# A change to a kernel

A Trainium2 kernel in Tile for eight cores. Each change is traced through the code before it is run; then its result is given, and at the end why.

## The reference

~~~python
import numpy as np
import jax
import jax.numpy as jnp
def _softmax(x, axis=-1):
    return jax.nn.softmax(x, axis=axis)
def _gelu(x):
    return jax.nn.gelu(x, approximate=True)
def _silu(x):
    return jax.nn.silu(x)
def _sigmoid(x):
    return jax.nn.sigmoid(x)
def _layernorm(x, axis=-1, eps=1e-05):
    m = jnp.mean(x, axis=axis, keepdims=True)
    v = jnp.var(x, axis=axis, keepdims=True)
    return (x - m) / jnp.sqrt(v + eps)
def _scatter_add(tgt, idx, src, axis=0):
    return tgt.at[idx].add(src)
def _segment_sum(src, seg, n):
    return jax.ops.segment_sum(src, seg, n)
kernel_name = 'mk_seq_postln_d1_jaxref_r4_f1e456'
def setup_float32(seed: int=0):
    np.random.seed(seed)
    _w = jnp.asarray
    def _L0_attn_setup():
        import jax, jax.numpy as jnp
        import numpy as np
        HIDDEN = 256
        HEADS = 16
        key = jax.random.key(0)
        ks = jax.random.split(key, 7)
        s = 1.0 / np.sqrt(HIDDEN)
        return {'x': jax.random.normal(ks[0], (4, 1024, HIDDEN), dtype=jnp.float32), 'Wq': jax.random.uniform(ks[1], (HIDDEN, HIDDEN), jnp.float32, -s, s), 'bq': jax.random.uniform(ks[2], (HIDDEN,), jnp.float32, -s, s), 'Wk': jax.random.uniform(ks[3], (HIDDEN, HIDDEN), jnp.float32, -s, s), 'bk': jax.random.uniform(ks[4], (HIDDEN,), jnp.float32, -s, s), 'Wv': jax.random.uniform(ks[5], (HIDDEN, HIDDEN), jnp.float32, -s, s), 'bv': jax.random.uniform(ks[6], (HIDDEN,), jnp.float32, -s, s)}
    _L0_attn_in = _L0_attn_setup()
    def _L0_ffn_setup():
        import jax, jax.numpy as jnp
        import numpy as np
        BLOCK = 16
        _GRID = jnp.array([0.0, 0.5, 1.0, 1.5, 2.0, 3.0, 4.0, 6.0], dtype=jnp.float32)
        _MID = jnp.array([0.25, 0.75, 1.25, 1.75, 2.5, 3.5, 5.0], dtype=jnp.float32)
        def fp4_quant_dequant(x):
            shape = x.shape
            xb = x.reshape(shape[:-1] + (shape[-1] // BLOCK, BLOCK))
            scale = jnp.max(jnp.abs(xb), axis=-1, keepdims=True) / 6.0
            scale = jnp.maximum(scale, jnp.float32(1e-12))
            xn = xb / scale
            idx = jnp.searchsorted(_MID, jnp.abs(xn))
            q = _GRID[idx] * jnp.sign(xn) * scale
            return q.reshape(shape)
        def fp4_linear(x, w):
            xq = fp4_quant_dequant(x)
            wq = fp4_quant_dequant(w)
            return jnp.einsum('bsk,nk->bsn', xq, wq)
        key = jax.random.key(0)
        k1, k2, k3, k4 = jax.random.split(key, 4)
        H, I = (256, 704)
        x = jax.random.normal(k1, (4, 1024, H), dtype=jnp.float32)
        w_gate = jax.random.normal(k2, (I, H), dtype=jnp.float32) * 0.02
        w_up = jax.random.normal(k3, (I, H), dtype=jnp.float32) * 0.02
        w_down = jax.random.normal(k4, (H, I), dtype=jnp.float32) * 0.02
        return {'x': x, 'w_gate': w_gate, 'w_up': w_up, 'w_down': w_down}
    _L0_ffn_in = _L0_ffn_setup()
    _d = {'L0_attn_x': _L0_attn_in['x'], 'L0_attn_Wq': _L0_attn_in['Wq'], 'L0_attn_bq': _L0_attn_in['bq'], 'L0_attn_Wk': _L0_attn_in['Wk'], 'L0_attn_bk': _L0_attn_in['bk'], 'L0_attn_Wv': _L0_attn_in['Wv'], 'L0_attn_bv': _L0_attn_in['bv'], 'L0_ffn_w_gate': _L0_ffn_in['w_gate'], 'L0_ffn_w_up': _L0_ffn_in['w_up'], 'L0_ffn_w_down': _L0_ffn_in['w_down']}
    _x0 = _d['L0_attn_x']
    _d['L0_attn_x'] = jax.random.normal(jax.random.fold_in(jax.random.key(0), 1), (8, 512, 256), dtype=_x0.dtype)
    del _x0
    return _d
def reference_float32(L0_attn_x, L0_attn_Wq, L0_attn_bq, L0_attn_Wk, L0_attn_bk, L0_attn_Wv, L0_attn_bv, L0_ffn_w_gate, L0_ffn_w_up, L0_ffn_w_down):
    def _L0_attn_ref(x, Wq, bq, Wk, bk, Wv, bv):
        import jax, jax.numpy as jnp
        import numpy as np
        HIDDEN = 256
        HEADS = 16
        batch, len_, hidden = x.shape
        xh = x.reshape(batch, HEADS, len_ // HEADS, hidden)
        q = jnp.einsum('bhcd,ed->bhce', xh, Wq) + bq
        k = jnp.einsum('bhcd,ed->bhce', xh, Wk) + bk
        v = jnp.einsum('bhcd,ed->bhce', xh, Wv) + bv
        score = jax.nn.softmax(jnp.einsum('bhce,bhke->bhck', q, k), axis=-1)
        out = jnp.einsum('bhck,bhke->bhce', score, v)
        return out.reshape(batch, len_, hidden)
    def _L0_ffn_ref(x, w_gate, w_up, w_down):
        import jax, jax.numpy as jnp
        import numpy as np
        BLOCK = 16
        _GRID = jnp.array([0.0, 0.5, 1.0, 1.5, 2.0, 3.0, 4.0, 6.0], dtype=jnp.float32)
        _MID = jnp.array([0.25, 0.75, 1.25, 1.75, 2.5, 3.5, 5.0], dtype=jnp.float32)
        def fp4_quant_dequant(x):
            shape = x.shape
            xb = x.reshape(shape[:-1] + (shape[-1] // BLOCK, BLOCK))
            scale = jnp.max(jnp.abs(xb), axis=-1, keepdims=True) / 6.0
            scale = jnp.maximum(scale, jnp.float32(1e-12))
            xn = xb / scale
            idx = jnp.searchsorted(_MID, jnp.abs(xn))
            q = _GRID[idx] * jnp.sign(xn) * scale
            return q.reshape(shape)
        def fp4_linear(x, w):
            xq = fp4_quant_dequant(x)
            wq = fp4_quant_dequant(w)
            return jnp.einsum('bsk,nk->bsn', xq, wq)
        gate = fp4_linear(x, w_gate)
        y = fp4_linear(x, w_up)
        h = jax.nn.silu(gate) * y
        return fp4_linear(h, w_down)
    x = L0_attn_x
    x = _layernorm(x + _L0_attn_ref(x, L0_attn_Wq, L0_attn_bq, L0_attn_Wk, L0_attn_bk, L0_attn_Wv, L0_attn_bv), axis=-1)
    x = _layernorm(x + _L0_ffn_ref(x, L0_ffn_w_gate, L0_ffn_w_up, L0_ffn_w_down), axis=-1)
    return x
_drawn_inputs = setup_float32
def setup_float32(seed=0):
    import zlib
    import numpy as np
    out = dict(_drawn_inputs(seed))
    spreads = {}
    factors = {}
    for name, (base, spread) in spreads.items():
        noise = np.random.default_rng([zlib.crc32(name.encode()), seed]).standard_normal(out[name].shape)
        drawn = base * np.exp(spread * noise) if base else spread * noise
        out[name] = jnp.asarray(drawn.astype(out[name].dtype))
    for name, factor in factors.items():
        out[name] = (out[name] * factor).astype(out[name].dtype)
    return out
def setup_inputs():
    return {k: jnp.asarray(v).astype(jnp.bfloat16) for k, v in setup_float32(0).items()}
def reference(**inputs):
    out = reference_float32(**{k: v.astype(jnp.float32) for k, v in inputs.items()})
    return jax.tree.map(lambda v: v.astype(jnp.bfloat16), out)
~~~

## The kernel

This version passes the check below.

~~~python
import math
import concourse.bass as bass
from concourse import mybir
from concourse.masks import make_identity
BF = mybir.dt.bfloat16
F32 = mybir.dt.float32
I16 = mybir.dt.int16
ALU = mybir.AluOpType
ACT = mybir.ActivationFunctionType
AX = mybir.AxisListType
PSUM = bass.MemoryType.PSUM
E = mybir.EngineType
PE, DVE, ACTE, POOL = E.PE, E.DVE, E.Activation, E.Pool
CORES = [list(range(8))]
def input_shard_spec():
    return {
        "L0_attn_x": (("core_a", "core_b", "hbm"), None, None),
        "L0_ffn_w_gate": (("core_a", "core_b", "hbm"), None),
        "L0_ffn_w_up": (("core_a", "core_b", "hbm"), None),
        "L0_ffn_w_down": (("core_a", "core_b", "hbm"), None),
    }
def kernel(tc, ins, outs):
    nc = tc.nc
    out = outs[0]
    x = ins["L0_attn_x"]
    wq, wk, wv = ins["L0_attn_Wq"], ins["L0_attn_Wk"], ins["L0_attn_Wv"]
    bq, bv = ins["L0_attn_bq"], ins["L0_attn_bv"]
    wg, wu, wd = ins["L0_ffn_w_gate"], ins["L0_ffn_w_up"], ins["L0_ffn_w_down"]
    V, S, G, T, SY = nc.vector, nc.scalar, nc.gpsimd, nc.tensor, nc.sync
    with nc.allow_low_precision("bf16 activations"), \
            tc.manual_schedule(engines={PE, DVE, ACTE, POOL}), \
            tc.tile_pool(name="sb", bufs=1) as sb, \
            tc.tile_pool(name="wk", bufs=2) as wkp, \
            tc.tile_pool(name="ps", bufs=4, space=PSUM) as psp:
        def psB(shape, dt, name):
            return psp.tile(shape, dt, name=name, tag="B")
        def psA(shape, dt, name):
            return psp.tile(shape, dt, name=name, tag="A", bufs=2)
        xs = sb.tile([128, 4, 256], BF, name="xs")
        wqs = sb.tile([128, 2, 256], BF, name="wqs")
        wks = sb.tile([128, 2, 256], BF, name="wks")
        wvs = sb.tile([128, 2, 256], BF, name="wvs")
        W = sb.tile([128, 608], BF, name="W")
        bqv = sb.tile([128, 2, 2], BF, name="bqv")
        warm = sb.tile([128, 512], BF, name="warm")
        V.memset(warm[:], 0.0)
        V.memset(W[:, 256:608], 0.0)
        SY.dma_start(out=xs[:], in_=x[0].rearrange("(t p) d -> p t d", p=128))
        SY.dma_start(out=wqs[:], in_=wq.rearrange("(c p) d -> p c d", p=128))
        SY.dma_start(out=wks[:], in_=wk.rearrange("(c p) d -> p c d", p=128))
        SY.dma_start(out=W[0:88, 0:256], in_=wg[:, :])
        SY.dma_start(out=W[88:128, 0:256], in_=wu[0:40, :])
        SY.dma_start(out=W[0:48, 256:512], in_=wu[40:88, :])
        for s in range(2):
            SY.dma_start(out=W[64 + 32 * s:96 + 32 * s, 256:608], in_=wd[:, 352 * s:352 * s + 352])
        SY.dma_start(out=bqv[:, 0, :], in_=bq.rearrange("(c p) -> p c", p=128))
        SY.dma_start(out=wvs[:], in_=wv.rearrange("(c p) d -> p c d", p=128))
        SY.dma_start(out=bqv[:, 1, :], in_=bv.rearrange("(c p) -> p c", p=128))
        S.preload_act_table_set("natural_log_exp_and_others")
        ident = sb.tile([128, 128], BF, name="ident")
        make_identity(nc, ident[:])
        eps = sb.tile([128, 1], F32, name="eps")
        V.memset(eps[:], 1e-5)
        ones = sb.tile([1, 128], BF, name="ones")
        V.memset(ones[:], 1.0)
        bmask = sb.tile([128, 4, 32], BF, name="bmask")
        V.memset(bmask[:], 0.0)
        for j in range(4):
            V.memset(bmask[32 * j:32 * j + 32, j, :], 1.0)
        cen = sb.tile([128, 2, 256], BF, name="cen")
        G.memset(cen[:], -1.0 / 256.0)
        for c in range(2):
            G.tensor_scalar(cen[:, c, 128 * c:128 * c + 128], ident[:], 1.0, -1.0 / 256.0, ALU.mult, ALU.add)
        mine = sb.tile([128, 544], BF, name="mine")
        G.memset(mine[:, 352:544], 0.0)
        pwm = psA([128, 512], F32, "pwm")
        for _ in range(6):
            T.matmul(pwm[:], warm[:, 0:128], warm[:], start=True, stop=True)
        xT = sb.tile([128, 2, 512], BF, name="xT")
        pxT = [psB([128, 512], BF, f"pxT{c}") for c in range(2)]
        for c in range(2):
            for t in range(4):
                T.transpose(pxT[c][:, 128 * t:128 * t + 128], xs[:, t, 128 * c:128 * c + 128], ident[:])
        S.copy(xT[:, 0, :], pxT[0][:])
        V.tensor_copy(xT[:, 1, :], pxT[1][:])
        As = sb.tile([128, 2, 256], BF, name="As")
        pA = psB([128, 2, 256], F32, "pA")
        for c in range(2):
            for e in range(2):
                T.matmul(pA[:, c, :], wqs[:, e, 128 * c:128 * c + 128], wks[:, e, :], start=(e == 0), stop=(e == 1))
        S.copy(As[:, 0, :], pA[:, 0, :])
        V.tensor_copy(As[:, 1, :], pA[:, 1, :])
        pT = psA([128, 2, 512], F32, "pT")
        for c in range(2):
            for k in range(2):
                T.matmul(pT[:, c, :], As[:, k, 128 * c:128 * c + 128], xT[:, k, :], start=(k == 0), stop=(k == 1))
        us = sb.tile([128, 2], F32, name="us")
        pu = psB([128, 2], F32, "pu")
        for c in range(2):
            for e in range(2):
                T.matmul(pu[:, c:c + 1], wks[:, e, 128 * c:128 * c + 128], bqv[:, 0, e:e + 1], start=(e == 0), stop=(e == 1))
        V.tensor_copy(us[:], pu[:])
        Ts = sb.tile([128, 2, 512], BF, name="Ts")
        S.activation(Ts[:, 0, :], pT[:, 0, :], ACT.Identity, bias=us[:, 0:1])
        V.tensor_scalar(Ts[:, 1, :], pT[:, 1, :], us[:, 1:2], None, ALU.add)
        pS = psB([128, 4, 32], F32, "pS")
        for t in range(4):
            for j in range(4):
                r = 128 * t + 32 * j
                for c in range(2):
                    T.matmul(pS[32 * j:32 * j + 32, t, :], Ts[:, c, r:r + 32], xT[:, c, r:r + 32],
                             start=(c == 0), stop=(c == 1), tile_position=(0, 32 * j))
        wvT = sb.tile([128, 2, 256], BF, name="wvT")
        pW = psA([128, 2, 256], F32, "pW")
        for c in range(2):
            for e in range(2):
                T.matmul(pW[:, c, :], wvs[:, e, 128 * c:128 * c + 128], cen[:, e, :], start=(e == 0), stop=(e == 1))
        pb = psB([1, 256], F32, "pb")
        for e in range(2):
            T.matmul(pb[:], bqv[:, 1, e:e + 1], cen[:, e, :], start=(e == 0), stop=(e == 1))
        S.copy(wvT[:], pW[:])
        bvc = sb.tile([1, 256], BF, name="bvc")
        S.copy(bvc[:], pb[:])
        def b3(ap, shape):
            return ap.unsqueeze(2).broadcast_to(shape)
        smax = sb.tile([128, 4], F32, name="smax")
        V.tensor_reduce(smax[:], pS[:], AX.X, ALU.max)
        amW = sb.tile([128, 38], F32, name="amW")
        sd = sb.tile([128, 4, 32], F32, name="sd")
        V.tensor_tensor(sd[:], pS[:], b3(smax[:], [128, 4, 32]), ALU.subtract)
        V.tensor_reduce(amW[:], W[:].rearrange("p (k e) -> p k e", e=16), AX.X, ALU.max, apply_absolute_value=True)
        pe = sb.tile([128, 4, 32], F32, name="pe")
        S.activation(pe[:], sd[:], ACT.Exp)
        ssum = sb.tile([128, 4], F32, name="ssum")
        V.tensor_reduce(ssum[:], pe[:], AX.X, ALU.add)
        sW = sb.tile([128, 38, 2], BF, name="sW")
        V.tensor_scalar(sW[:], b3(amW[:], [128, 38, 2]), 1.0 / 3.0, 2e-12, ALU.mult, ALU.max)
        V.reciprocal(ssum[:], ssum[:])
        rW = sb.tile([128, 38], F32, name="rW")
        V.reciprocal(rW[:], sW[:, :, 0])
        pn = sb.tile([128, 4, 32], BF, name="pn")
        V.tensor_tensor(pn[:], pe[:], b3(ssum[:], [128, 4, 32]), ALU.mult)
        vW = sb.tile([128, 8, 76], BF, name="vW")
        pnT = sb.tile([128, 4, 32], BF, name="pnT")
        V.transpose(pnT[:], pn[:])
        V.tensor_tensor(vW[:].rearrange("p e (k h) -> p e k h", h=2), W[:].rearrange("p (k h e) -> p e k h", h=2, e=8),
                        rW[:].unsqueeze(1).unsqueeze(3).broadcast_to([128, 8, 38, 2]), ALU.mult)
        pt = sb.tile([128, 4, 4, 32], BF, name="pt")
        V.tensor_tensor(pt[:], pnT[:].unsqueeze(2).broadcast_to([128, 4, 4, 32]),
                        bmask[:].unsqueeze(1).broadcast_to([128, 4, 4, 32]), ALU.mult)
        mW = sb.tile([128, 8, 76], I16, name="mW")
        def magic(m, v):
            V.tensor_scalar(m, v.bitcast(I16), 0x7FFF, None, ALU.bitwise_and)
            V.tensor_scalar(m, m.bitcast(BF), 0.75, 64.0, ALU.max, ALU.mult)
        magic(mW[:], vW[:])
        V.tensor_tensor(vW[:], vW[:], mW[:], ALU.add)
        V.tensor_tensor(vW[:], vW[:], mW[:], ALU.subtract)
        qA = sb.tile([128, 8, 32], BF, name="qA")
        qB = sb.tile([128, 8, 44], BF, name="qB")
        sWf = sW[:].rearrange("p k h -> p (k h)")
        V.tensor_tensor(qA[:], vW[:, :, 0:32], sWf[:, 0:32].unsqueeze(1).broadcast_to([128, 8, 32]), ALU.mult)
        qU = sb.tile([48, 8, 32], BF, name="qU")
        V.tensor_tensor(qU[:], vW[0:48, :, 32:64], sWf[0:48, 32:64].unsqueeze(1).broadcast_to([48, 8, 32]), ALU.mult)
        V.tensor_tensor(qB[64:128], vW[64:128, :, 32:76], sWf[64:128, 32:76].unsqueeze(1).broadcast_to([64, 8, 44]), ALU.mult)
        Vs = sb.tile([128, 4, 256], BF, name="Vs")
        for h in range(2):
            pV = psA([128, 2, 256], F32, "pV")
            for i in range(2):
                t = 2 * h + i
                for c in range(2):
                    T.matmul(pV[:, i, :], xT[:, c, 128 * t:128 * t + 128], wvT[:, c, :], start=(c == 0), stop=False)
                T.matmul(pV[:, i, :], ones[:], bvc[:], start=False, stop=True)
            S.copy(Vs[:, 2 * h:2 * h + 2, :], pV[:])
        pY = [psB([128, 2, 256], F32, f"pY{h}") for h in range(2)]
        for h in range(2):
            for i in range(2):
                t = 2 * h + i
                for c in range(2):
                    T.matmul(pY[h][:, i, :], xT[:, c, 128 * t:128 * t + 128], cen[:, c, :], start=(c == 0), stop=False)
                T.matmul(pY[h][:, i, :], pt[:, t].rearrange("p j r -> p (j r)"), Vs[:, t, :], start=False, stop=True)
        pG = psA([128, 2, 176], BF, "pG")
        for c in range(2):
            T.transpose(pG[:, c, 0:128], qA[:, 4 * c:4 * c + 4, :].rearrange("p e k -> p (e k)"), ident[:])
            T.transpose(pG[:, c, 128:176], qU[:, 4 * c:4 * c + 4, :].rearrange("p e k -> p (e k)"), ident[:48, :48])
        V.tensor_copy(mine[:, 0:352].rearrange("p (x e b) -> p x e b", x=4, e=8),
                      pG[:].rearrange("p c (w b e) -> p (c w) e b", w=2, e=8))
        pD = psA([128, 3, 64], BF, "pD")
        qBf = qB[64:128].rearrange("p e b -> p (e b)")
        for ch in range(3):
            n = 128 if ch < 2 else 96
            T.transpose(pD[:n, ch, :], qBf[:, 128 * ch:128 * ch + n], ident[64:128, 64:128])
        V.tensor_copy(mine[:, 352:480], pD[:, 0:2, :].rearrange("p a f -> p (a f)"))
        V.tensor_copy(mine[:96, 480:544], pD[:96, 2, :])
        every = sb.tile([128, 8, 544], BF, name="every")
        with tc.collective(replica_groups=CORES, shared_outs=[every[:]], sems=1) as cc:
            (recv,) = cc.sems
            inc = cc.remote_dma_broadcast_einops(every[:], mine[:], remote_sem=recv, repeat="R p f -> S p R f")
            cc.wait_inc(recv, inc, acquire=[every[:]])
        x1 = sb.tile([128, 4, 8, 32], BF, name="x1")
        xq = sb.tile([128, 4, 8, 32], BF, name="xq")
        xqT = sb.tile([128, 2, 512], BF, name="xqT")
        for h in range(2):
            ssq = wkp.tile([128, 2], F32, name="ssq")
            for i in range(2):
                junk = wkp.tile([128, 256], BF, name="junk")
                S.activation(junk[:], pY[h][:, i, :], ACT.Square, accum_out=ssq[:, i:i + 1])
            am = wkp.tile([128, 2, 16], F32, name="amx")
            V.tensor_reduce(am[:], pY[h][:].rearrange("p t (kb e) -> p t kb e", e=16), AX.X, ALU.max, apply_absolute_value=True)
            rstd = wkp.tile([128, 2], F32, name="rstd")
            S.activation(rstd[:], ssq[:], ACT.Ln, scale=1.0 / 256.0, bias=eps[:])
            S.activation(rstd[:], rstd[:], ACT.Exp, scale=-0.5)
            for i in range(2):
                t = 2 * h + i
                S.activation(x1[:, t].rearrange("p e (k h) -> p e k h", h=2),
                             pY[h][:, i, :].rearrange("p (k h e) -> p e k h", e=8, h=2),
                             ACT.Identity, scale=rstd[:, i:i + 1])
            V.tensor_tensor(am[:], am[:], b3(rstd[:], [128, 2, 16]), ALU.mult)
            s = wkp.tile([128, 2, 32], BF, name="sx")
            s2 = s[:].rearrange("p t (k h) -> p (t k) h", h=2)
            V.tensor_scalar(s2, b3(am[:].rearrange("p t k -> p (t k)"), [128, 32, 2]), 1.0 / 3.0, 2e-12, ALU.mult, ALU.max)
            rr = wkp.tile([128, 32], F32, name="rrx")
            V.reciprocal(rr[:], s2[:, :, 0])
            r = wkp.tile([128, 2, 32], BF, name="rx")
            V.tensor_copy(r[:].rearrange("p t (k h) -> p (t k) h", h=2), b3(rr[:], [128, 32, 2]))
            v = wkp.tile([128, 2, 8, 32], BF, name="vx")
            m = wkp.tile([128, 2, 8, 32], I16, name="mx")
            V.tensor_tensor(v[:], x1[:, 2 * h:2 * h + 2], b3(r[:], [128, 2, 8, 32]), ALU.mult)
            magic(m[:], v[:])
            V.tensor_tensor(v[:], v[:], m[:], ALU.add)
            V.tensor_tensor(v[:], v[:], m[:], ALU.subtract)
            V.tensor_tensor(xq[:, 2 * h:2 * h + 2], v[:], b3(s[:], [128, 2, 8, 32]), ALU.mult)
            pq = psB([128, 2, 256], BF, "pq")
            for i in range(2):
                xf = xq[:, 2 * h + i].rearrange("p e k -> p (e k)")
                for c in range(2):
                    T.transpose(pq[:, c, 128 * i:128 * i + 128], xf[:, 128 * c:128 * c + 128], ident[:])
            if h == 0:
                evac0 = pq
            else:
                S.copy(xqT[:, :, 0:256], evac0[:])
                S.preload_act_table_set("silu_and_others")
                S.copy(xqT[:, :, 256:512], pq[:])
        sg, up, hhs = {}, {}, {}
        def gateup(t):
            for w, store in ((0, sg), (1, up)):
                p = psA([128, 2, 512], F32, "pgu")
                for s in range(2):
                    for c in range(2):
                        o = c * 176 + w * 88
                        T.matmul(p[:, s, 0:352], xqT[:, c, 128 * t:128 * t + 128],
                                 every[:, 4 * s:4 * s + 4, o:o + 88].rearrange("p r (e b) -> p e r b", e=8),
                                 start=(c == 0), stop=(c == 1))
                dst = sb.tile([128, 2, 352], BF, name=f"gu{t}{w}")
                if w == 0:
                    S.activation(dst[:], p[:, :, 0:352], ACT.Silu)
                else:
                    S.copy(dst[:], p[:, :, 0:352])
                store[t] = dst
        SH = [128, 2, 8, 44]
        st8 = {}
        def qa(t, mag):
            hh = wkp.tile(SH, BF, name="hh")
            V.tensor_tensor(hh[:].rearrange("p s e b -> p s (e b)"), sg[t][:], up[t][:], ALU.mult)
            am = wkp.tile([128, 2, 22], F32, name="amh")
            V.tensor_reduce(am[:], hh[:].rearrange("p s e (b h) -> p s b h e", h=2), AX.XY, ALU.max, apply_absolute_value=True)
            s = wkp.tile([128, 2, 44], BF, name="sh")
            s2 = s[:].rearrange("p s (b h) -> p (s b) h", h=2)
            V.tensor_scalar(s2, b3(am[:].rearrange("p s b -> p (s b)"), [128, 44, 2]), 1.0 / 3.0, 2e-12, ALU.mult, ALU.max)
            rr = wkp.tile([128, 44], F32, name="rrh")
            V.reciprocal(rr[:], s2[:, :, 0])
            r = wkp.tile([128, 2, 44], BF, name="rh")
            V.tensor_copy(r[:].rearrange("p s (b h) -> p (s b) h", h=2), b3(rr[:], [128, 44, 2]))
            v = wkp.tile(SH, BF, name="vh")
            m = wkp.tile(SH, I16, name="mh")
            V.tensor_tensor(v[:], hh[:], b3(r[:], SH), ALU.mult)
            if mag == "act":
                sq = wkp.tile(SH, BF, name="sqh")
                S.activation(sq[:], v[:], ACT.Square, scale=math.sqrt(64.0 / 3.0))
                G.tensor_scalar(m[:], sq[:], 128.0 / 3.0, 1.0, ALU.add, ALU.mult)
            else:
                magic(m[:], v[:])
            st8[t] = (v, m, s)
        def qb(t, eng):
            v, m, s = st8[t]
            V.tensor_tensor(v[:], v[:], m[:], ALU.add)
            V.tensor_tensor(v[:], v[:], m[:], ALU.subtract)
            hq = wkp.tile(SH, BF, name="hq")
            eng.tensor_tensor(hq[:], v[:], b3(s[:], SH), ALU.mult)
            hhs[t] = hq
        hTs, p2s, mvs = {}, {}, {}
        def ht(t, eng1):
            pH = psB([128, 2, 3, 128], BF, "pH")
            for s in range(2):
                hf = hhs[t][:, s].rearrange("p e b -> p (e b)")
                for ch in range(3):
                    n = 128 if ch < 2 else 96
                    T.transpose(pH[:n, s, ch, :], hf[:, 128 * ch:128 * ch + n], ident[:])
            hT = wkp.tile([128, 2, 3, 128], BF, name="hT")
            if eng1 is S:
                S.copy(hT[:, :, 0:2, :], pH[:, :, 0:2, :])
                S.copy(hT[:96, :, 2, :], pH[:96, :, 2, :])
            else:
                V.tensor_copy(hT[:, 0, 0:2, :], pH[:, 0, 0:2, :])
                S.copy(hT[:, 1, 0:2, :], pH[:, 1, 0:2, :])
                V.tensor_copy(hT[:96, 0, 2, :], pH[:96, 0, 2, :])
                S.copy(hT[:96, 1, 2, :], pH[:96, 1, 2, :])
            hTs[t] = hT
        def down(t):
            p2 = psB([128, 256], F32, "p2")
            T.matmul(p2[:], ident[:], x1[:, t].rearrange("p e k -> p k e"), start=True, stop=False)
            for s in range(2):
                for ch in range(3):
                    n = 128 if ch < 2 else 96
                    o = 352 + ch * 64 + s * 32
                    T.matmul(p2[:], hTs[t][:n, s, ch, :], every[:n, :, o:o + 32], start=False, stop=(s == 1 and ch == 2))
            p2s[t] = p2
        def stats(t):
            st = wkp.tile([128, 6], F32, name="st2")
            V.bn_stats(st[:], p2s[t][:])
            mv = wkp.tile([128, 2], F32, name="mv2", bufs=4)
            V.bn_aggr(mv[:], st[:])
            mvs[t] = mv
        rsts = {}
        def rs(t):
            rstd = wkp.tile([128, 1], F32, name="rstd2", bufs=4)
            S.activation(rstd[:], mvs[t][:, 1:2], ACT.Ln, bias=eps[:])
            S.activation(rstd[:], rstd[:], ACT.Exp, scale=-0.5)
            rsts[t] = rstd
        def send(t):
            ob = wkp.tile([128, 256], BF, name="ob", bufs=4)
            V.tensor_scalar(ob[:], p2s[t][:], mvs[t][:, 0:1], rsts[t][:, 0:1], ALU.subtract, ALU.mult)
            ga = sb.tile([128, 8, 256], BF, name=f"gath{t}")
            with tc.collective(replica_groups=CORES, shared_outs=[ga[:]], sems=1) as cc:
                (recv,) = cc.sems
                inc = cc.remote_dma_broadcast_einops(ga[:], ob[:], remote_sem=recv, repeat="R p f -> S p R f")
                cc.wait_inc(recv, inc, acquire=[ga[:]])
            SY.dma_start(out=out.rearrange("b (t p) d -> t p b d", p=128)[t], in_=ga[:])
        gateup(0)
        gateup(1)
        qa(0, "act")
        gateup(2)
        qa(1, "act")
        qb(0, G)
        gateup(3)
        S.preload_act_table_set("natural_log_exp_and_others")
        ht(0, S)
        down(0)
        qa(2, "act")
        qb(1, G)
        stats(0)
        rs(0)
        ht(1, S)
        down(1)
        qa(3, "dve")
        send(0)
        qb(2, G)
        stats(1)
        rs(1)
        qb(3, V)
        send(1)
        ht(2, S)
        down(2)
        ht(3, V)
        down(3)
        stats(2)
        rs(2)
        send(2)
        stats(3)
        rs(3)
        send(3)
~~~

## The check

Each version is built for the chip and then run in the instruction-level simulator with its race detector on. The run must end, and the outputs must be finite and agree with the reference within bounds. A version can fail by a data race, a semaphore race, a deadlock, NaN or inf, wrong values, a read of memory that it has not written, or a refusal by the build. The simulator fills memory that was never written with NaN and refuses most reads of bytes that still belong to an earlier tile. Tile gives a tile its slot at its first write; tiles of one tag take their slots in the order in which the code first writes them, while other ready work may be reordered; a deadlock over slots is found when the kernel is built.

## Change 1, to the kernel above

~~~diff
--- before.py
+++ after.py
@@ -48,12 +48,12 @@
         SY.dma_start(out=xs[:], in_=x[0].rearrange("(t p) d -> p t d", p=128))
         SY.dma_start(out=wqs[:], in_=wq.rearrange("(c p) d -> p c d", p=128))
         SY.dma_start(out=wks[:], in_=wk.rearrange("(c p) d -> p c d", p=128))
+        SY.dma_start(out=bqv[:, 0, :], in_=bq.rearrange("(c p) -> p c", p=128))
         SY.dma_start(out=W[0:88, 0:256], in_=wg[:, :])
         SY.dma_start(out=W[88:128, 0:256], in_=wu[0:40, :])
         SY.dma_start(out=W[0:48, 256:512], in_=wu[40:88, :])
         for s in range(2):
             SY.dma_start(out=W[64 + 32 * s:96 + 32 * s, 256:608], in_=wd[:, 352 * s:352 * s + 352])
-        SY.dma_start(out=bqv[:, 0, :], in_=bq.rearrange("(c p) -> p c", p=128))
         SY.dma_start(out=wvs[:], in_=wv.rearrange("(c p) d -> p c d", p=128))
         SY.dma_start(out=bqv[:, 1, :], in_=bv.rearrange("(c p) -> p c", p=128))
         S.preload_act_table_set("natural_log_exp_and_others")
@@ -73,173 +73,223 @@
             G.tensor_scalar(cen[:, c, 128 * c:128 * c + 128], ident[:], 1.0, -1.0 / 256.0, ALU.mult, ALU.add)
         mine = sb.tile([128, 544], BF, name="mine")
         G.memset(mine[:, 352:544], 0.0)
-        pwm = psA([128, 512], F32, "pwm")
-        for _ in range(6):
-            T.matmul(pwm[:], warm[:, 0:128], warm[:], start=True, stop=True)
-        xT = sb.tile([128, 2, 512], BF, name="xT")
+        def fill(n, w=512):
+            pwm = psB([128, 512], F32, "pwm")
+            for _ in range(n):
+                T.matmul(pwm[:, 0:w], warm[:, 0:128], warm[:, 0:w], start=True, stop=True)
+        fill(5)
+        def b3(ap, shape):
+            return ap.unsqueeze(2).broadcast_to(shape)
+        def magic_bits(m, v):
+            V.tensor_scalar(m, v.bitcast(I16), 0x7FFF, None, ALU.bitwise_and)
+        def magic_scale(m):
+            V.tensor_scalar(m, m.bitcast(BF), 0.75, 64.0, ALU.max, ALU.mult)
+        xT = [sb.tile([128, 512], BF, name=f"xT{c}") for c in range(2)]
         pxT = [psB([128, 512], BF, f"pxT{c}") for c in range(2)]
         for c in range(2):
             for t in range(4):
                 T.transpose(pxT[c][:, 128 * t:128 * t + 128], xs[:, t, 128 * c:128 * c + 128], ident[:])
-        S.copy(xT[:, 0, :], pxT[0][:])
-        V.tensor_copy(xT[:, 1, :], pxT[1][:])
-        As = sb.tile([128, 2, 256], BF, name="As")
-        pA = psB([128, 2, 256], F32, "pA")
+        S.copy(xT[0][:], pxT[0][:])
+        V.tensor_copy(xT[1][:], pxT[1][:])
+        As = [sb.tile([128, 256], BF, name=f"As{c}") for c in range(2)]
+        pA = [psB([128, 256], F32, f"pA{c}") for c in range(2)]
         for c in range(2):
             for e in range(2):
-                T.matmul(pA[:, c, :], wqs[:, e, 128 * c:128 * c + 128], wks[:, e, :], start=(e == 0), stop=(e == 1))
-        S.copy(As[:, 0, :], pA[:, 0, :])
-        V.tensor_copy(As[:, 1, :], pA[:, 1, :])
-        pT = psA([128, 2, 512], F32, "pT")
-        for c in range(2):
-            for k in range(2):
-                T.matmul(pT[:, c, :], As[:, k, 128 * c:128 * c + 128], xT[:, k, :], start=(k == 0), stop=(k == 1))
+                T.matmul(pA[c][:], wqs[:, e, 128 * c:128 * c + 128], wks[:, e, :], start=(e == 0), stop=(e == 1))
+        S.copy(As[0][:], pA[0][:])
+        V.tensor_copy(As[1][:], pA[1][:])
         us = sb.tile([128, 2], F32, name="us")
         pu = psB([128, 2], F32, "pu")
         for c in range(2):
             for e in range(2):
                 T.matmul(pu[:, c:c + 1], wks[:, e, 128 * c:128 * c + 128], bqv[:, 0, e:e + 1], start=(e == 0), stop=(e == 1))
-        V.tensor_copy(us[:], pu[:])
-        Ts = sb.tile([128, 2, 512], BF, name="Ts")
-        S.activation(Ts[:, 0, :], pT[:, 0, :], ACT.Identity, bias=us[:, 0:1])
-        V.tensor_scalar(Ts[:, 1, :], pT[:, 1, :], us[:, 1:2], None, ALU.add)
+        S.copy(us[:], pu[:])
+        pT = [psB([128, 512], F32, f"pT{c}") for c in range(2)]
+        for c in range(2):
+            for k in range(2):
+                T.matmul(pT[c][:], As[k][:, 128 * c:128 * c + 128], xT[k][:], start=(k == 0), stop=(k == 1))
+        amW = sb.tile([128, 38], F32, name="amW")
+        V.tensor_reduce(amW[:], W[:].rearrange("p (k e) -> p k e", e=16), AX.X, ALU.max, apply_absolute_value=True)
+        Ts = [sb.tile([128, 512], BF, name=f"Ts{c}") for c in range(2)]
+        S.activation(Ts[0][:], pT[0][:], ACT.Identity, bias=us[:, 0:1])
+        V.tensor_scalar(Ts[1][:], pT[1][:], us[:, 1:2], None, ALU.add)
+        pY = [psA([128, 2, 256], F32, f"pY{h}") for h in range(2)]
+        def resid(h):
+            for i in range(2):
+                t = 2 * h + i
+                for c in range(2):
+                    T.matmul(pY[h][:, i, :], xT[c][:, 128 * t:128 * t + 128], cen[:, c, :],
+                             start=(c == 0), stop=False, skip_group_check=True)
+        wvT = sb.tile([128, 2, 256], BF, name="wvT")
+        pW = psB([128, 2, 256], F32, "pW")
+        for c in range(2):
+            for e in range(2):
+                T.matmul(pW[:, c, :], wvs[:, e, 128 * c:128 * c + 128], cen[:, e, :], start=(e == 0), stop=(e == 1))
+        S.copy(wvT[:], pW[:])
         pS = psB([128, 4, 32], F32, "pS")
         for t in range(4):
             for j in range(4):
                 r = 128 * t + 32 * j
                 for c in range(2):
-                    T.matmul(pS[32 * j:32 * j + 32, t, :], Ts[:, c, r:r + 32], xT[:, c, r:r + 32],
+                    T.matmul(pS[32 * j:32 * j + 32, t, :], Ts[c][:, r:r + 32], xT[c][:, r:r + 32],
                              start=(c == 0), stop=(c == 1), tile_position=(0, 32 * j))
-        wvT = sb.tile([128, 2, 256], BF, name="wvT")
-        pW = psA([128, 2, 256], F32, "pW")
-        for c in range(2):
-            for e in range(2):
-                T.matmul(pW[:, c, :], wvs[:, e, 128 * c:128 * c + 128], cen[:, e, :], start=(e == 0), stop=(e == 1))
         pb = psB([1, 256], F32, "pb")
         for e in range(2):
             T.matmul(pb[:], bqv[:, 1, e:e + 1], cen[:, e, :], start=(e == 0), stop=(e == 1))
-        S.copy(wvT[:], pW[:])
         bvc = sb.tile([1, 256], BF, name="bvc")
         S.copy(bvc[:], pb[:])
-        def b3(ap, shape):
-            return ap.unsqueeze(2).broadcast_to(shape)
+        Vs = sb.tile([128, 4, 256], BF, name="Vs")
+        pVs = []
+        for h in range(2):
+            pV = psB([128, 2, 256], F32, "pV")
+            for i in range(2):
+                t = 2 * h + i
+                for c in range(2):
+                    T.matmul(pV[:, i, :], xT[c][:, 128 * t:128 * t + 128], wvT[:, c, :], start=(c == 0), stop=False)
+                T.matmul(pV[:, i, :], ones[:], bvc[:], start=False, stop=True)
+            pVs.append(pV)
+            resid(h)
+        sW = sb.tile([128, 38, 2], BF, name="sW")
+        V.tensor_scalar(sW[:], b3(amW[:], [128, 38, 2]), 1.0 / 3.0, 2e-12, ALU.mult, ALU.max)
+        rW = sb.tile([128, 38], F32, name="rW")
+        V.reciprocal(rW[:], sW[:, :, 0])
         smax = sb.tile([128, 4], F32, name="smax")
         V.tensor_reduce(smax[:], pS[:], AX.X, ALU.max)
-        amW = sb.tile([128, 38], F32, name="amW")
         sd = sb.tile([128, 4, 32], F32, name="sd")
         V.tensor_tensor(sd[:], pS[:], b3(smax[:], [128, 4, 32]), ALU.subtract)
-        V.tensor_reduce(amW[:], W[:].rearrange("p (k e) -> p k e", e=16), AX.X, ALU.max, apply_absolute_value=True)
         pe = sb.tile([128, 4, 32], F32, name="pe")
         S.activation(pe[:], sd[:], ACT.Exp)
+        vW = sb.tile([128, 8, 76], BF, name="vW")
+        V.tensor_tensor(vW[:].rearrange("p e (k h) -> p e k h", h=2), W[:].rearrange("p (k h e) -> p e k h", h=2, e=8),
+                        rW[:].unsqueeze(1).unsqueeze(3).broadcast_to([128, 8, 38, 2]), ALU.mult)
+        S.copy(Vs[:, 0:2, :], pVs[0][:])
+        S.copy(Vs[:, 2:4, :], pVs[1][:])
         ssum = sb.tile([128, 4], F32, name="ssum")
         V.tensor_reduce(ssum[:], pe[:], AX.X, ALU.add)
-        sW = sb.tile([128, 38, 2], BF, name="sW")
-        V.tensor_scalar(sW[:], b3(amW[:], [128, 38, 2]), 1.0 / 3.0, 2e-12, ALU.mult, ALU.max)
+        mW = sb.tile([128, 8, 76], I16, name="mW")
+        magic_bits(mW[:], vW[:])
         V.reciprocal(ssum[:], ssum[:])
-        rW = sb.tile([128, 38], F32, name="rW")
-        V.reciprocal(rW[:], sW[:, :, 0])
+        magic_scale(mW[:])
         pn = sb.tile([128, 4, 32], BF, name="pn")
         V.tensor_tensor(pn[:], pe[:], b3(ssum[:], [128, 4, 32]), ALU.mult)
-        vW = sb.tile([128, 8, 76], BF, name="vW")
+        V.tensor_tensor(vW[:], vW[:], mW[:], ALU.add)
         pnT = sb.tile([128, 4, 32], BF, name="pnT")
         V.transpose(pnT[:], pn[:])
-        V.tensor_tensor(vW[:].rearrange("p e (k h) -> p e k h", h=2), W[:].rearrange("p (k h e) -> p e k h", h=2, e=8),
-                        rW[:].unsqueeze(1).unsqueeze(3).broadcast_to([128, 8, 38, 2]), ALU.mult)
+        V.tensor_tensor(vW[:], vW[:], mW[:], ALU.subtract)
         pt = sb.tile([128, 4, 4, 32], BF, name="pt")
         V.tensor_tensor(pt[:], pnT[:].unsqueeze(2).broadcast_to([128, 4, 4, 32]),
                         bmask[:].unsqueeze(1).broadcast_to([128, 4, 4, 32]), ALU.mult)
-        mW = sb.tile([128, 8, 76], I16, name="mW")
-        def magic(m, v):
-            V.tensor_scalar(m, v.bitcast(I16), 0x7FFF, None, ALU.bitwise_and)
-            V.tensor_scalar(m, m.bitcast(BF), 0.75, 64.0, ALU.max, ALU.mult)
-        magic(mW[:], vW[:])
-        V.tensor_tensor(vW[:], vW[:], mW[:], ALU.add)
-        V.tensor_tensor(vW[:], vW[:], mW[:], ALU.subtract)
         qA = sb.tile([128, 8, 32], BF, name="qA")
+        qU = sb.tile([48, 8, 32], BF, name="qU")
         qB = sb.tile([128, 8, 44], BF, name="qB")
         sWf = sW[:].rearrange("p k h -> p (k h)")
         V.tensor_tensor(qA[:], vW[:, :, 0:32], sWf[:, 0:32].unsqueeze(1).broadcast_to([128, 8, 32]), ALU.mult)
-        qU = sb.tile([48, 8, 32], BF, name="qU")
         V.tensor_tensor(qU[:], vW[0:48, :, 32:64], sWf[0:48, 32:64].unsqueeze(1).broadcast_to([48, 8, 32]), ALU.mult)
         V.tensor_tensor(qB[64:128], vW[64:128, :, 32:76], sWf[64:128, 32:76].unsqueeze(1).broadcast_to([64, 8, 44]), ALU.mult)
-        Vs = sb.tile([128, 4, 256], BF, name="Vs")
         for h in range(2):
-            pV = psA([128, 2, 256], F32, "pV")
             for i in range(2):
                 t = 2 * h + i
-                for c in range(2):
-                    T.matmul(pV[:, i, :], xT[:, c, 128 * t:128 * t + 128], wvT[:, c, :], start=(c == 0), stop=False)
-                T.matmul(pV[:, i, :], ones[:], bvc[:], start=False, stop=True)
-            S.copy(Vs[:, 2 * h:2 * h + 2, :], pV[:])
-        pY = [psB([128, 2, 256], F32, f"pY{h}") for h in range(2)]
-        for h in range(2):
-            for i in range(2):
-                t = 2 * h + i
-                for c in range(2):
-                    T.matmul(pY[h][:, i, :], xT[:, c, 128 * t:128 * t + 128], cen[:, c, :], start=(c == 0), stop=False)
-                T.matmul(pY[h][:, i, :], pt[:, t].rearrange("p j r -> p (j r)"), Vs[:, t, :], start=False, stop=True)
-        pG = psA([128, 2, 176], BF, "pG")
+                T.matmul(pY[h][:, i, :], pt[:, t].rearrange("p j r -> p (j r)"), Vs[:, t, :], start=False, stop=True,
+                         skip_group_check=True)
+        pG = psB([128, 2, 176], BF, "pG")
         for c in range(2):
             T.transpose(pG[:, c, 0:128], qA[:, 4 * c:4 * c + 4, :].rearrange("p e k -> p (e k)"), ident[:])
             T.transpose(pG[:, c, 128:176], qU[:, 4 * c:4 * c + 4, :].rearrange("p e k -> p (e k)"), ident[:48, :48])
-        V.tensor_copy(mine[:, 0:352].rearrange("p (x e b) -> p x e b", x=4, e=8),
-                      pG[:].rearrange("p c (w b e) -> p (c w) e b", w=2, e=8))
-        pD = psA([128, 3, 64], BF, "pD")
+        pD = psB([128, 3, 64], BF, "pD")
         qBf = qB[64:128].rearrange("p e b -> p (e b)")
         for ch in range(3):
             n = 128 if ch < 2 else 96
             T.transpose(pD[:n, ch, :], qBf[:, 128 * ch:128 * ch + n], ident[64:128, 64:128])
-        V.tensor_copy(mine[:, 352:480], pD[:, 0:2, :].rearrange("p a f -> p (a f)"))
-        V.tensor_copy(mine[:96, 480:544], pD[:96, 2, :])
+        def mine_evac():
+            V.tensor_copy(mine[:, 0:352].rearrange("p (x e b) -> p x e b", x=4, e=8),
+                          pG[:].rearrange("p c (w b e) -> p (c w) e b", w=2, e=8))
+            V.tensor_copy(mine[:, 352:480], pD[:, 0:2, :].rearrange("p a f -> p (a f)"))
+            V.tensor_copy(mine[:96, 480:544], pD[:96, 2, :])
         every = sb.tile([128, 8, 544], BF, name="every")
-        with tc.collective(replica_groups=CORES, shared_outs=[every[:]], sems=1) as cc:
-            (recv,) = cc.sems
-            inc = cc.remote_dma_broadcast_einops(every[:], mine[:], remote_sem=recv, repeat="R p f -> S p R f")
-            cc.wait_inc(recv, inc, acquire=[every[:]])
+        def gather():
+            with tc.collective(replica_groups=CORES, shared_outs=[every[:]], sems=1) as cc:
+                (recv,) = cc.sems
+                inc = cc.remote_dma_broadcast_einops(every[:], mine[:], remote_sem=recv, repeat="R p f -> S p R f")
+                cc.wait_inc(recv, inc, acquire=[every[:]])
         x1 = sb.tile([128, 4, 8, 32], BF, name="x1")
         xq = sb.tile([128, 4, 8, 32], BF, name="xq")
-        xqT = sb.tile([128, 2, 512], BF, name="xqT")
-        for h in range(2):
-            ssq = wkp.tile([128, 2], F32, name="ssq")
+        xqT = [sb.tile([128, 2, 256], BF, name=f"xqT{h}") for h in range(2)]
+        ssq, rstd, am, sx, rr, rx, vx, mx, pq = ([None, None] for _ in range(9))
+        def ln_sq(h):
+            ssq[h] = sb.tile([128, 2], F32, name=f"ssq{h}")
             for i in range(2):
                 junk = wkp.tile([128, 256], BF, name="junk")
-                S.activation(junk[:], pY[h][:, i, :], ACT.Square, accum_out=ssq[:, i:i + 1])
-            am = wkp.tile([128, 2, 16], F32, name="amx")
-            V.tensor_reduce(am[:], pY[h][:].rearrange("p t (kb e) -> p t kb e", e=16), AX.X, ALU.max, apply_absolute_value=True)
-            rstd = wkp.tile([128, 2], F32, name="rstd")
-            S.activation(rstd[:], ssq[:], ACT.Ln, scale=1.0 / 256.0, bias=eps[:])
-            S.activation(rstd[:], rstd[:], ACT.Exp, scale=-0.5)
+                S.activation(junk[:], pY[h][:, i, :], ACT.Square, accum_out=ssq[h][:, i:i + 1])
+        def ln_rs(h):
+            rstd[h] = sb.tile([128, 2], F32, name=f"rstd{h}")
+            S.activation(rstd[h][:], ssq[h][:], ACT.Ln, scale=1.0 / 256.0, bias=eps[:])
+            S.activation(rstd[h][:], rstd[h][:], ACT.Exp, scale=-0.5)
+        def ln_amax(h):
+            am[h] = sb.tile([128, 2, 16], F32, name=f"amx{h}")
+            V.tensor_reduce(am[h][:], pY[h][:].rearrange("p t (kb e) -> p t kb e", e=16), AX.X, ALU.max,
+                            apply_absolute_value=True)
+        def ln_x1(h):
             for i in range(2):
                 t = 2 * h + i
                 S.activation(x1[:, t].rearrange("p e (k h) -> p e k h", h=2),
                              pY[h][:, i, :].rearrange("p (k h e) -> p e k h", e=8, h=2),
-                             ACT.Identity, scale=rstd[:, i:i + 1])
-            V.tensor_tensor(am[:], am[:], b3(rstd[:], [128, 2, 16]), ALU.mult)
-            s = wkp.tile([128, 2, 32], BF, name="sx")
-            s2 = s[:].rearrange("p t (k h) -> p (t k) h", h=2)
-            V.tensor_scalar(s2, b3(am[:].rearrange("p t k -> p (t k)"), [128, 32, 2]), 1.0 / 3.0, 2e-12, ALU.mult, ALU.max)
-            rr = wkp.tile([128, 32], F32, name="rrx")
-            V.reciprocal(rr[:], s2[:, :, 0])
-            r = wkp.tile([128, 2, 32], BF, name="rx")
-            V.tensor_copy(r[:].rearrange("p t (k h) -> p (t k) h", h=2), b3(rr[:], [128, 32, 2]))
-            v = wkp.tile([128, 2, 8, 32], BF, name="vx")
-            m = wkp.tile([128, 2, 8, 32], I16, name="mx")
-            V.tensor_tensor(v[:], x1[:, 2 * h:2 * h + 2], b3(r[:], [128, 2, 8, 32]), ALU.mult)
-            magic(m[:], v[:])
-            V.tensor_tensor(v[:], v[:], m[:], ALU.add)
-            V.tensor_tensor(v[:], v[:], m[:], ALU.subtract)
-            V.tensor_tensor(xq[:, 2 * h:2 * h + 2], v[:], b3(s[:], [128, 2, 8, 32]), ALU.mult)
-            pq = psB([128, 2, 256], BF, "pq")
+                             ACT.Identity, scale=rstd[h][:, i:i + 1])
+        def xsteps(h):
+            sx[h] = sb.tile([128, 2, 32], BF, name=f"sx{h}")
+            rr[h] = sb.tile([128, 32], F32, name=f"rrx{h}")
+            rx[h] = sb.tile([128, 2, 32], BF, name=f"rx{h}")
+            vx[h] = sb.tile([128, 2, 8, 32], BF, name=f"vx{h}")
+            mx[h] = sb.tile([128, 2, 8, 32], I16, name=f"mx{h}")
+            s2 = sx[h][:].rearrange("p t (k h) -> p (t k) h", h=2)
+            v, m = vx[h][:], mx[h][:]
+            return [
+                lambda: V.tensor_tensor(am[h][:], am[h][:], b3(rstd[h][:], [128, 2, 16]), ALU.mult),
+                lambda: V.tensor_scalar(s2, b3(am[h][:].rearrange("p t k -> p (t k)"), [128, 32, 2]), 1.0 / 3.0, 2e-12,
+                                        ALU.mult, ALU.max),
+                lambda: V.reciprocal(rr[h][:], s2[:, :, 0]),
+                lambda: V.tensor_copy(rx[h][:].rearrange("p t (k h) -> p (t k) h", h=2), b3(rr[h][:], [128, 32, 2])),
+                lambda: V.tensor_tensor(v, x1[:, 2 * h:2 * h + 2], b3(rx[h][:], [128, 2, 8, 32]), ALU.mult),
+                lambda: magic_bits(m, v),
+                lambda: magic_scale(m),
+                lambda: V.tensor_tensor(v, v, m, ALU.add),
+                lambda: V.tensor_tensor(v, v, m, ALU.subtract),
+                lambda: V.tensor_tensor(xq[:, 2 * h:2 * h + 2], v, b3(sx[h][:], [128, 2, 8, 32]), ALU.mult),
+            ]
+        def xtrans(h):
+            pq[h] = psB([128, 2, 256], BF, "pq")
             for i in range(2):
                 xf = xq[:, 2 * h + i].rearrange("p e k -> p (e k)")
                 for c in range(2):
-                    T.transpose(pq[:, c, 128 * i:128 * i + 128], xf[:, 128 * c:128 * c + 128], ident[:])
-            if h == 0:
-                evac0 = pq
-            else:
-                S.copy(xqT[:, :, 0:256], evac0[:])
-                S.preload_act_table_set("silu_and_others")
-                S.copy(xqT[:, :, 256:512], pq[:])
+                    T.transpose(pq[h][:, c, 128 * i:128 * i + 128], xf[:, 128 * c:128 * c + 128], ident[:])
+        ln_sq(0)
+        ln_amax(0)
+        mine_evac()
+        gather()
+        ln_rs(0)
+        ln_sq(1)
+        ln_x1(0)
+        ln_rs(1)
+        x0, x1s = xsteps(0), xsteps(1)
+        for k in range(4):
+            x0[k]()
+        ln_amax(1)
+        ln_x1(1)
+        x0[4]()
+        x1s[0]()
+        x0[5]()
+        x1s[1]()
+        x0[6]()
+        x1s[2]()
+        x0[7]()
+        x1s[3]()
+        x0[8]()
+        x0[9]()
+        fill(6)
+        xtrans(0)
+        S.preload_act_table_set("silu_and_others")
+        S.copy(xqT[0][:], pq[0][:])
+        for k in range(4, 10):
+            x1s[k]()
         sg, up, hhs = {}, {}, {}
         def gateup(t):
             for w, store in ((0, sg), (1, up)):
@@ -247,7 +297,7 @@
                 for s in range(2):
                     for c in range(2):
                         o = c * 176 + w * 88
-                        T.matmul(p[:, s, 0:352], xqT[:, c, 128 * t:128 * t + 128],
+                        T.matmul(p[:, s, 0:352], xqT[t // 2][:, c, 128 * (t % 2):128 * (t % 2) + 128],
                                  every[:, 4 * s:4 * s + 4, o:o + 88].rearrange("p r (e b) -> p e r b", e=8),
                                  start=(c == 0), stop=(c == 1))
                 dst = sb.tile([128, 2, 352], BF, name=f"gu{t}{w}")
@@ -260,33 +310,45 @@
         st8 = {}
         def qa(t, mag):
             hh = wkp.tile(SH, BF, name="hh")
-            V.tensor_tensor(hh[:].rearrange("p s e b -> p s (e b)"), sg[t][:], up[t][:], ALU.mult)
             am = wkp.tile([128, 2, 22], F32, name="amh")
-            V.tensor_reduce(am[:], hh[:].rearrange("p s e (b h) -> p s b h e", h=2), AX.XY, ALU.max, apply_absolute_value=True)
             s = wkp.tile([128, 2, 44], BF, name="sh")
             s2 = s[:].rearrange("p s (b h) -> p (s b) h", h=2)
-            V.tensor_scalar(s2, b3(am[:].rearrange("p s b -> p (s b)"), [128, 44, 2]), 1.0 / 3.0, 2e-12, ALU.mult, ALU.max)
             rr = wkp.tile([128, 44], F32, name="rrh")
-            V.reciprocal(rr[:], s2[:, :, 0])
             r = wkp.tile([128, 2, 44], BF, name="rh")
-            V.tensor_copy(r[:].rearrange("p s (b h) -> p (s b) h", h=2), b3(rr[:], [128, 44, 2]))
             v = wkp.tile(SH, BF, name="vh")
             m = wkp.tile(SH, I16, name="mh")
-            V.tensor_tensor(v[:], hh[:], b3(r[:], SH), ALU.mult)
+            st8[t] = (v, m, s)
+            ops = [
+                lambda: V.tensor_tensor(hh[:].rearrange("p s e b -> p s (e b)"), sg[t][:], up[t][:], ALU.mult),
+                lambda: V.tensor_reduce(am[:], hh[:].rearrange("p s e (b h) -> p s b h e", h=2), AX.XY, ALU.max,
+                                        apply_absolute_value=True),
+                lambda: V.tensor_scalar(s2, b3(am[:].rearrange("p s b -> p (s b)"), [128, 44, 2]), 1.0 / 3.0, 2e-12,
+                                        ALU.mult, ALU.max),
+                lambda: V.reciprocal(rr[:], s2[:, :, 0]),
+                lambda: V.tensor_copy(r[:].rearrange("p s (b h) -> p (s b) h", h=2), b3(rr[:], [128, 44, 2])),
+                lambda: V.tensor_tensor(v[:], hh[:], b3(r[:], SH), ALU.mult),
+            ]
             if mag == "act":
-                sq = wkp.tile(SH, BF, name="sqh")
-                S.activation(sq[:], v[:], ACT.Square, scale=math.sqrt(64.0 / 3.0))
-                G.tensor_scalar(m[:], sq[:], 128.0 / 3.0, 1.0, ALU.add, ALU.mult)
+                def sq():
+                    q = wkp.tile(SH, BF, name="sqh")
+                    S.activation(q[:], v[:], ACT.Square, scale=math.sqrt(64.0 / 3.0))
+                    G.tensor_scalar(m[:], q[:], 128.0 / 3.0, 1.0, ALU.add, ALU.mult)
+                ops.append(sq)
             else:
-                magic(m[:], v[:])
-            st8[t] = (v, m, s)
+                ops += [lambda: magic_bits(m[:], v[:]), lambda: magic_scale(m[:])]
+            return ops
         def qb(t, eng):
             v, m, s = st8[t]
-            V.tensor_tensor(v[:], v[:], m[:], ALU.add)
-            V.tensor_tensor(v[:], v[:], m[:], ALU.subtract)
             hq = wkp.tile(SH, BF, name="hq")
-            eng.tensor_tensor(hq[:], v[:], b3(s[:], SH), ALU.mult)
             hhs[t] = hq
+            return [
+                lambda: V.tensor_tensor(v[:], v[:], m[:], ALU.add),
+                lambda: V.tensor_tensor(v[:], v[:], m[:], ALU.subtract),
+                lambda: eng.tensor_tensor(hq[:], v[:], b3(s[:], SH), ALU.mult),
+            ]
+        def run(ops):
+            for o in ops:
+                o()
         hTs, p2s, mvs = {}, {}, {}
         def ht(t, eng1):
             pH = psB([128, 2, 3, 128], BF, "pH")
@@ -336,30 +398,40 @@
                 cc.wait_inc(recv, inc, acquire=[ga[:]])
             SY.dma_start(out=out.rearrange("b (t p) d -> t p b d", p=128)[t], in_=ga[:])
         gateup(0)
+        xtrans(1)
+        V.tensor_copy(xqT[1][:], pq[1][:])
         gateup(1)
-        qa(0, "act")
         gateup(2)
-        qa(1, "act")
-        qb(0, G)
+        a0 = qa(0, "act")
+        run(a0)
+        a1 = qa(1, "act")
+        run(a1)
         gateup(3)
         S.preload_act_table_set("natural_log_exp_and_others")
+        def mix(a, b):
+            a[0]()
+            b[0]()
+            a[1]()
+            b[1]()
+            a[2]()
+            b[2]()
+            run(a[3:])
+        mix(qa(2, "act"), qb(0, G))
         ht(0, S)
         down(0)
-        qa(2, "act")
-        qb(1, G)
+        mix(qa(3, "dve"), qb(1, G))
+        ht(1, S)
+        down(1)
+        run(qb(2, G))
         stats(0)
         rs(0)
-        ht(1, S)
-        down(1)
-        qa(3, "dve")
+        ht(2, S)
+        down(2)
+        run(qb(3, V))
         send(0)
-        qb(2, G)
         stats(1)
         rs(1)
-        qb(3, V)
         send(1)
-        ht(2, S)
-        down(2)
         ht(3, V)
         down(3)
         stats(2)
~~~

### Trace

1. The hunks in order.
- DMA of `bq` into `bqv[:, 0, :]` moves ahead of the `W` loads.
- Warm-up becomes `fill(n)` with tag B. `xT`, `As`, `pA`, `pT`, `Ts` are split into per-half tiles; `pT` moves to B.
- `pY[0..1]` move to tag A. `resid(h)` issues their centred-x matmuls early with `skip_group_check=True`; the attention matmuls come later.
- `pW`, `pV`, `pG`, `pD` move to B. Weight quantisation is interleaved with softmax on DVE.
- `mine_evac`, `gather` and layernorm become functions, interleaved by hand; `xqT` is split by half.
- `qa`/`qb` return op lists, and `mix` interleaves them. The tail is reordered.

2. Space in PSUM. Tag A's largest tile is `pgu`, [128,2,512] F32 = 4096 B = 2 banks, times 2 slots = 4 banks. Tag B's tiles are at most 2048 B (`pT`, `pW`, `pV`, `pwm`), and `pH` is 2·3·128·2 = 1536 B, so 4 slots = 4 banks. The total is 8 of 8. It fits.

3. Do B slots deadlock in the front part? First writes run pwm, pxT0, pxT1, pA0, pA1, pu, pT0, pT1, pW, pS, pb, pV0, pV1, pG, pD, pwm, pq0, pq1.
- pA1 takes pwm's slot, which has no reader. pu waits for `S.copy(xT[0])`, pT0 for the copy of xT[1], pT1 for As[0], pW for As[1].
- pS waits for `S.copy(us[:], pu[:])`, pb for Ts[0], pV0 for Ts[1], pV1 for `S.copy(wvT[:], pW[:])`.
- pG can take pS's slot after `sd`, and pD pb's after `bvc`; rotation in the other order is also satisfied.
- The second pwm and pq0 wait for the two `Vs` copies; pq1 waits for `mine_evac` or the finished fill.

Each release sits earlier in its engine's order than anything that depends on the new tile. No cycle is present.

4. Tag A: pY0, pY1, then eight pgu. The first pgu needs pY0's last reader, `ln_x1(0)`; the second needs `ln_x1(1)`. Both are printed before `gateup(0)`. Neither depends on a gateup. This closes.

5. Accumulation in `pY`. The tile is [128, 2, 256] F32 = 2048 B per partition, one whole bank: i=0 in columns 0-255, i=1 in columns 256-511. The old code ran, per i, two `cen` matmuls and then the `pt` matmul, so i=0 was complete before i=1 began. Now `resid(h)` runs

`T.matmul(pY[h][:, i, :], xT[c]..., cen[:, c, :], start=(c == 0), stop=False, skip_group_check=True)`

for both i, and only later does

`T.matmul(pY[h][:, i, :], pt[:, t]..., Vs[:, t, :], start=False, stop=True, ...)`

run for both. Does i=1's `start=True` touch i=0's open group? The Trainium skill's PSUM page says yes: a starting matmul clears the written bits over the whole 2 KiB bank, in every quadrant it writes, while leaving data. M is 128, so all four quadrants are affected.

6. The bits by hand for h=0.
- i=0, c=0, start: all 512 columns cleared; 0-255 overwritten and set.
- i=0, c=1: bits set, so it adds. Columns 0-255 hold centred x of rows 0-127.
- i=1, c=0, start: all 512 columns cleared again, including 0-255; 256-511 overwritten and set.
- i=1, c=1: adds into 256-511.
- Attention, i=0, start=False: columns 0-255 have clear bits, so the product overwrites the residual, and the bits become set.
- Attention, i=1, start=False: columns 256-511 are set, so it adds.

Thus t=0 holds only the centred attention output, while t=1 holds residual plus attention.

7. Does anything between restore the bits of columns 0-255? PE work between `resid(0)` and the attention matmuls is pV1, `resid(1)` and nothing else; those write other banks. Engine writes never set the bits, and no engine writes pY. `resid(1)` does the same to pY1, so t=2 also loses its residual. PE executes in issue order, and the code order is fixed by `tc.manual_schedule`. The clear therefore precedes the attention matmul on every schedule. `skip_group_check=True` stands on exactly these matmuls; by its name it skips a group check, and it does not change the flags.

8. Size of the effect. `ln_sq` and `ln_x1` read pY. For t=0 and t=2 (256 of each core's 512 rows) x1 becomes the normalised attention output without x. The reference normalises `x + attn`, with x of unit variance; attention output is an average of projected values and is no copy of x. x1 then feeds both the FFN and the residual in `down`. The numbers stay finite: the variance is positive and `eps` is added. This is far outside a bf16 bound.

9. Could a different group share this hazard? `pu` finishes c=0 (e=0,1) before c=1 starts. `pV` finishes each i with the `ones` matmul before the next i. `pS` finishes each (t, j) pair before the next. `pgu` places each s in its own bank (512 F32). All of these close.

10. Could a build deadlock come first, in `mix`? In `mix(qa(2, "act"), qb(0, G))`, a[2] writes tag `sh` for t=2 before b[2] reads `sh` of t=0; with 2 slots, a[2] on DVE must wait for b[2] on POOL. b[2] needs b[1], which is printed before a[2] on DVE, and POOL's earlier work is the `m` ops of t=0 and t=1. b[2]'s new `hq` tile has a free slot. The wait is one-way: DVE on POOL. `mix(qa(3, "dve"), qb(1, G))` has the same shape, with `hq` in its second slot. `vh` and `mh` of t=2 are first written after b[2]. No cycle is found.

11. Tail B slots: pH0, p2_0, pH1, p2_1, pH2, p2_2, pH3, p2_3. If p2_2 has to wait for p2_0, that waits for `send(0)`'s read on DVE, which follows `run(qb(3, V))` and `rs(0)`. Neither needs `down(2)`. pH3 and p2_3 follow `send(1)`. This closes.

12. Other new accesses. `S.copy(us[:], pu[:])` writes F32 into SBUF on ACT, which is legal. `xqT[t // 2][:, c, 128 * (t % 2):...]` stays within 256 columns, and half 1 is written by `V.tensor_copy(xqT[1][:], pq[1][:])` before `gateup(2)`. `x1s[4]` follows `ln_x1(1)`. `qA`, `qU`, `qB` are written before pG and pD read them. `mine[96:128, 480:544]` still has its memset. `rstd[h]` is written by `ln_rs` before each reader. Nothing unwritten is read.

13. Weighing. The certain fault is in steps 5 to 7: i=1's start clears i=0's bits, so the later attention matmul replaces the residual for t=0 and t=2. It raises no error and leaves finite numbers. The `mix` slot wait is only a remote possibility. The forecast is wrong values.

Verdict before the run: it gives wrong values (chance of passing: 4 in 100).

### Result

The version gave wrong values.

~~~text
AssertionError: relative error 7.677875e-01 > 2e-2
assert 0.7677874946856421 < 0.02
~~~

## Trying a fix

Steps 5 to 8 found this: relative error 7.677875e-01 against 2e-2 fits `pY` losing its residual for t=0 and t=2. Each bank needs one start, on its first matmul; i=1's columns then have clear bits and overwrite. This keeps the early `resid` and the slot plan.

~~~diff
--- before.py
+++ after.py
@@ -120,5 +120,5 @@
                 for c in range(2):
                     T.matmul(pY[h][:, i, :], xT[c][:, 128 * t:128 * t + 128], cen[:, c, :],
-                             start=(c == 0), stop=False, skip_group_check=True)
+                             start=(i == 0 and c == 0), stop=False, skip_group_check=True)
         wvT = sb.tile([128, 2, 256], BF, name="wvT")
         pW = psB([128, 2, 256], F32, "pW")
~~~

The i=0, c=0 matmul clears the bank once. At i=1, c=0 the bits of columns 256-511 are clear, so it overwrites; every later matmul, attention included, adds. Queue order on PE keeps this sequence, and no tile, slot or operand changes. What remains is a second numeric slip hidden behind the large error, for instance in the interleaved quantisation; its operand order and slots read correctly, so passing is likely. Chance of passing: 93 in 100.

The patched version passed the check.

The pass confirms that the second start in each `pY` bank was the whole fault. The patch cures it and gives up no overlap or part of the change; the patched version was not run on a chip. `skip_group_check=True` stays, so the run says nothing of what it skips. Another place to mend is the shape of `pY`: tag A's slots already span two banks, room for one bank per `i`.

## Why change 1 failed

The Trainium skill's PSUM page decides the case: on trn2 a starting matmul clears the written bits, not the data, over its whole 2 KiB bank in each quadrant it writes, and a later matmul without the flag overwrites where it finds a clear bit. Before the change each `i` finished its `pt` matmul before the next `i` started. A chip would be harmed too: the page reports the overwrite as measured, with no error raised.

The trace in hindsight. The forecast was right. Steps 5 to 7 decided it, and they hold. For pY1 the attention matmuls of h=0 also intervene; they write pY0, so its bits stay clear too.

Steps 3, 10 and 11 closed the slot doubts; the version built and ran to its comparison, which settles them. The remark in step 7 on `skip_group_check`, "by its name", was a guess. The patched version keeps the flag on the same matmuls, so its pass does not test that guess; it does show that the flag alone brings no wrong values.

To carry over. When a change splits an accumulation into an early and a late part, count the bytes of the PSUM tile and check whether another group's `start=True` falls in the same 2 KiB bank and quadrants before the first group ends, above all where `skip_group_check=True` is added.
